# Transformer block: masked attention beside a top-2 mixture-of-experts feed-forward network

A Trainium2 kernel in raw Bass, and a series of changes to it. Each change is traced through the code, then its result is given.

The front end takes the eight batches in turn. Vector normalises, tensor forms the query, key, value and gate products, scalar and vector split queries and keys into two `F32R` parts, and sync stores these to `q_stack` and `k_stack`. Vector then ranks the tokens per expert, and gpsimd scatters the normalised rows into `slot_x`. Attention runs sixteen groups per batch: score maxima go through the two `bD` banks, scores through `bA`, exponentials into the two halves of `probs`, and products with `v_aug` accumulate in `bPV` over eight groups. Turns 2 to 5 also run two experts each, stored to `slot_y`; gpsimd gathers those rows and vector adds them to `acc`. Semaphores order the engines against each other: `s_d` and `s_dd` count the `bD` steps, `s_exp` and `s_pv` the exponentials and products, `s_slot` the memset of `ones` and the `slot_y` stores.

## The inputs

The reference program's inputs, by name, type and shape:

~~~text
L0_attn_x: float32 [8, 512, 128]
L0_attn_wq_w: float32 [128, 128]
L0_attn_wq_b: float32 [128]
L0_attn_wk_w: float32 [128, 128]
L0_attn_wk_b: float32 [128]
L0_attn_wv_w: float32 [128, 128]
L0_attn_wv_b: float32 [128]
L0_attn_wo_w: float32 [128, 128]
L0_attn_wo_b: float32 [128]
L0_ffn_gate_w: float32 [128, 8]
L0_ffn_c_fc: float32 [8, 128, 512]
L0_ffn_fc_bias: float32 [8, 1, 512]
L0_ffn_c_proj: float32 [8, 512, 128]
L0_ffn_proj_bias: float32 [8, 1, 128]
~~~

## The kernel

This version passes the check below.

~~~python
from contextlib import ExitStack
import concourse.bass as bass
from concourse import mybir
from concourse.alu_op_type import AluOpType as ALU
F32 = mybir.dt.float32
F32R = mybir.dt.float32r
I32 = mybir.dt.int32
ACT = mybir.ActivationFunctionType
AX = mybir.AxisListType
P = 128
B, T, C = 8, 512, 128
H, DH = 16, 8
E, TOPK = 8, 2
HID = 4 * C
N = B * T
CAP = int(1.25 * N * TOPK / E)
SLOTS = E * CAP
NT = N // P
TT = T // P
HC = HID // P
ST = CAP // P
SCALE = float(DH) ** -0.5
EPS = 1e-5
MASKED = -float(2 ** 100)
UH = 8
UNITS = H // UH
GROUPS = 2 * TT
GB = UNITS * GROUPS
HALVES = 2 * UNITS
ROWS = 4 * DH
TAIL = 2 * ROWS
MASKROW = TAIL + 4
BIGSLOT = 4.0 * SLOTS
CH = [(0, 512), (512, 512), (1024, 256)]
NCH = len(CH)
KN = TOPK * NT
EXPERTS_FROM, EXPERTS_TO = 2, 6
assert 2 * (EXPERTS_TO - EXPERTS_FROM) == E
N_CONST = 13
WR_DMAS, LOAD_DMAS, ZERO_DMAS = 4, 5, 4
D_FIRST = (GROUPS + 4) * TT
D_TURN = GB * TT + 4
D_EXPERTS = 2 * 2 * NCH
D_EXPERTS_FROM = D_FIRST + EXPERTS_FROM * D_TURN + D_TURN
class Count:
    def __init__(self, base=0):
        self.base, self.local, self.turn, self.per = base, 0, None, 0
    def enter(self, turn, per):
        self.base, self.local = self.base + self.local, 0
        self.turn, self.per = turn, per
    def leave(self, turns):
        assert self.local == self.per, (self.local, self.per)
        self.base, self.local, self.turn = self.base + turns * self.per, 0, None
    def step(self, k=1):
        self.local += k
    def least(self, k=0):
        return self.base + self.local + k
    def value(self, k=0):
        if self.turn is None:
            return self.least(k)
        return self.turn * self.per + self.least(k)
def build(nc, x, wq, wk, wv, gate, wo, bq, bk, bv, bo, c_fc, fcb, c_proj, pjb, ident_d, prefix_d, keys_d, tail_d, out):
    with ExitStack() as ctx:
        def sb(name, shape, dt=F32):
            return ctx.enter_context(nc.sbuf_tensor(name, shape, dt))
        def ps(name):
            return ctx.enter_context(nc.psum_tensor(name, [P, 512], F32))
        def sem(name):
            return ctx.enter_context(nc.semaphore(name))
        q_stack = nc.dram_tensor("q_stack", [B, H * ROWS, T], F32, kind="Internal").ap()
        k_stack = nc.dram_tensor("k_stack", [B, H * ROWS, T], F32, kind="Internal").ap()
        mask_row = nc.dram_tensor("mask_row", [B, T], F32, kind="Internal").ap()
        slot_x = nc.dram_tensor("slot_x", [SLOTS, C], F32, kind="Internal").ap()
        slot_y = nc.dram_tensor("slot_y", [SLOTS, C], F32, kind="Internal").ap()
        ident = sb("ident", [P, P])
        prefix = sb("prefix", [P, P])
        ones = sb("ones", [P, P])
        keys = sb("keys", [P, 2 * E])
        tail = sb("tail", [P, 3])
        wq_s, wk_s, wo_s = sb("wq_s", [C, C]), sb("wk_s", [C, C]), sb("wo_s", [C, C])
        wvg_s = sb("wvg_s", [C, C + E])
        bq_s, bk_s = sb("bq_s", [C, 1]), sb("bk_s", [C, 1])
        bv_s, bo_s = sb("bv_s", [P, C]), sb("bo_s", [P, C])
        acc = sb("acc", [P, NT, C])
        xn_all = sb("xn_all", [P, NT, C])
        v_all = sb("v_all", [P, NT, C])
        K = [sb(f"K{u}", [P, UH, T], F32R) for u in range(UNITS)]
        Q = [sb(f"Q{u}", [P, UH // 2, T], F32R) for u in range(UNITS)]
        zeros4 = sb("zeros4", [4, 2, T], F32R)
        probs = sb("probs", [P, 8, T])
        v_aug = sb("v_aug", [P, TT, H, 32])
        nmax = [sb(f"nmax{q}", [P, TT, 4]) for q in range(2)]
        nmhl = [sb(f"nmhl{q}", [P, TT, 4, 2], F32R) for q in range(2)]
        nmT = [sb(f"nmT{q}", [8, T], F32R) for q in range(2)]
        pv_s = sb("pv_s", [P, T])
        rsum = sb("rsum", [P, TT, 4, 2])
        attn = sb("attn", [P, TT, C])
        attnT = sb("attnT", [C, T])
        hid = sb("hid", [P, HC, CAP])
        xe = sb("xe", [P, ST, C])
        xeT = sb("xeT", [C, CAP])
        ye = sb("ye", [P, ST, C])
        wfc = [sb(f"wfc{q}", [C, HID]) for q in range(2)]
        wpj = [sb(f"wpj{q}", [P, HC, C]) for q in range(2)]
        fcb_s = [sb(f"fcb{q}", [P, HC]) for q in range(2)]
        pjb_s = [sb(f"pjb{q}", [P, C]) for q in range(2)]
        hid_f = hid[:, :, :].rearrange("p a b -> p (a b)")
        parts = {(w, q): hid_f[:, (2 * w + q) * 2 * T:(2 * w + q + 1) * 2 * T].rearrange("p (s t) -> p s t", s=2)
                 for w in range(2) for q in range(2)}
        xst = [xe[:, TT * q:TT * (q + 1), :] for q in range(2)]
        xT = [xeT[:, T * q:T * (q + 1)] for q in range(2)]
        stats = [sb(f"stats{q}", [P, TT, 6]) for q in range(2)]
        mv = [sb(f"mv{q}", [P, TT, 2]) for q in range(2)]
        var = [sb(f"var{q}", [P, TT]) for q in range(2)]
        std = [sb(f"std{q}", [P, TT]) for q in range(2)]
        rstd = [sb(f"rstd{q}", [P, TT]) for q in range(2)]
        mrow = [sb(f"mrow{q}", [1, T], F32R) for q in range(2)]
        logit = sb("logit", [P, NT, E])
        r_eq = sb("r_eq", [P, NT, E])
        r_key = sb("r_key", [P, NT, E])
        top = sb("top", [P, TOPK, NT])
        kmax = sb("kmax", [P, NT])
        hot = sb("hot", [P, KN, E])
        scan = sb("scan", [P, KN, E])
        rank = sb("rank", [P, KN, E])
        r_at = sb("r_at", [P, KN])
        r_base = sb("r_base", [P, KN])
        keep = sb("keep", [P, KN])
        gap = sb("gap", [P, NT])
        prob = sb("prob", [P, KN])
        wgt = sb("wgt", [P, KN])
        slot_f = sb("slot_f", [P, KN])
        put_f = sb("put_f", [P, KN])
        put_i = sb("put_i", [P, KN], I32)
        get_i = sb("get_i", [P, KN], I32)
        bA = [ps(f"bA{n}") for n in range(4)]
        bD = [ps(f"bD{n}") for n in range(2)]
        bPV = ps("bPV")
        bX = ps("bX")
        s_const = sem("s_const")
        s_fill = sem("s_fill")
        s_rows = sem("s_rows")
        s_xin = [sem("s_xin0"), sem("s_xin1")]
        s_var = sem("s_var")
        s_std = sem("s_std")
        s_xn = sem("s_xn")
        s_copy = sem("s_copy")
        s_tp = sem("s_tp")
        s_xT = sem("s_xT")
        s_qk = sem("s_qk")
        s_hi = sem("s_hi")
        s_lo = sem("s_lo")
        s_vg = sem("s_vg")
        s_ve = sem("s_ve")
        s_mask = sem("s_mask")
        s_wr = [sem("s_wr0"), sem("s_wr1")]
        s_hot = sem("s_hot")
        s_rank = sem("s_rank")
        s_gap = sem("s_gap")
        s_gexp = sem("s_gexp")
        s_route = sem("s_route")
        s_put = sem("s_put")
        s_chain = sem("s_chain")
        s_load = [[sem(f"s_load{u}{q}") for q in range(2)] for u in range(UNITS)]
        s_st = sem("s_st")
        s_exp = sem("s_exp")
        s_pv = sem("s_pv")
        s_pvo = sem("s_pvo")
        s_d = sem("s_d")
        s_dd = sem("s_dd")
        s_nm = sem("s_nm")
        s_nt = sem("s_nt")
        s_ne = sem("s_ne")
        s_nq = [sem("s_nq0"), sem("s_nq1")]
        s_vaug = sem("s_vaug")
        s_w = [sem("s_w0"), sem("s_w1")]
        s_xe = sem("s_xe")
        s_up = sem("s_up")
        s_ge = sem("s_ge")
        s_zero = sem("s_zero")
        s_slot = sem("s_slot")
        s_get = [sem(f"s_get{n}") for n in range(4)]
        s_comb = sem("s_comb")
        s_out = sem("s_out")
        x_v = x.rearrange("(n p) c -> p n c", p=P)
        out_v = out.rearrange("(n p) c -> p n c", p=P)
        slot_x_v = slot_x.rearrange("(e s p) c -> e p s c", s=ST, p=P)
        slot_y_v = slot_y.rearrange("(e s p) c -> e p s c", s=ST, p=P)
        def rows(t, b, k=0, n=TT):
            return t[:, bass.ds(b * TT + k, n), :]
        def wait(eng, s, value):
            if not isinstance(value, int) or value > 0:
                eng.wait_ge(s, value)
        def each_batch(eng, step):
            for q in range(2):
                step(q, q)
            with eng.Fori(1, B // 2) as i:
                for q in range(2):
                    step(i * 2 + q, q)
        def each_turn(eng, counts, turn):
            for start, end, experts in ((0, EXPERTS_FROM, False), (EXPERTS_FROM, EXPERTS_TO, True)):
                with eng.Fori(start, end) as b:
                    for c, per, more in counts:
                        c.enter(b - start if start else b, per + more * experts)
                    turn(b, experts, False)
                for c, _, _ in counts:
                    c.leave(end - start)
            for b in range(EXPERTS_TO, B):
                turn(b, False, b == B - 1)
        block = ctx.enter_context(nc.Block())
        @block.sync
        def _(sp):
            for t, src in ((ident, ident_d), (wq_s, wq), (wk_s, wk), (bq_s, bq), (bk_s, bk), (tail, tail_d),
                           (prefix, prefix_d), (keys, keys_d), (wo_s, wo)):
                sp.dma_start(t[:], src).then_inc(s_const, 16)
            sp.dma_start(wvg_s[:, 0:C], wv).then_inc(s_const, 16)
            sp.dma_start(wvg_s[:, C:C + E], gate).then_inc(s_const, 16)
            sp.dma_start(bv_s[:], bv.to_broadcast([P, C])).then_inc(s_const, 16)
            sp.dma_start(bo_s[:], bo.to_broadcast([P, C])).then_inc(s_const, 16)
            def load_x(b, q):
                sp.dma_start(rows(acc, b), rows(x_v, b)).then_inc(s_xin[q], 16)
            def write_stacks(b, q):
                sp.wait_ge(s_lo, b * 2 + 2)
                pq = parts[0, q].rearrange("p s t -> p (s t)")
                pk = parts[1, q]
                dq = q_stack[b].rearrange("(c r s) t -> c r (s t)", r=2, s=2)
                dk = k_stack[b].rearrange("(c s) t -> c s t", s=4)
                sp.dma_start(dq, pq[:, None, :].to_broadcast([P, 2, 2 * T])).then_inc(s_wr[q], 16)
                for s in range(2):
                    sp.dma_start(dk[:, 2 * s:2 * s + 2, :], pk[:, s:s + 1, :].to_broadcast([P, 2, T])).then_inc(s_wr[q], 16)
                sp.wait_ge(s_mask, b + 1)
                sp.dma_start(mask_row[bass.ds(b, 1), :], mrow[q][:].bitcast(F32)).then_inc(s_wr[q], 16)
            load_x(0, 0)
            load_x(1, 1)
            with sp.Fori(0, B // 2 - 1) as i:
                for q in range(2):
                    sp.wait_ge(s_xn, i * 2 + q + 1)
                    load_x(i * 2 + q + 2, q)
                    write_stacks(i * 2 + q, q)
            for q in range(2):
                write_stacks(B - 2 + q, q)
            def load_quad(b, u, q):
                pair0 = u * (UH // 2) + 2 * q
                qs = q_stack[b].rearrange("(pair r) t -> r pair t", r=2 * ROWS)
                ks = k_stack[b].rearrange("(pair e r) t -> e r pair t", e=2, r=ROWS)
                kd = K[u][:, 4 * q:4 * q + 4, :].bitcast(F32).rearrange("p (pair e) t -> p e pair t", e=2)
                sp.dma_start(Q[u][0:2 * ROWS, 2 * q:2 * q + 2, :].bitcast(F32), qs[:, pair0:pair0 + 2, :]).then_inc(s_load[u][q], 16)
                for e in range(2):
                    sp.dma_start(kd[e * ROWS:(e + 1) * ROWS, e, :, :], ks[e, :, pair0:pair0 + 2, :]
                                 ).then_inc(s_load[u][q], 16)
                sp.dma_start(K[u][MASKROW:MASKROW + 1, 4 * q:4 * q + 4, :].bitcast(F32),
                             mask_row[bass.ds(b, 1), None, :].to_broadcast([1, 4, T])).then_inc(s_load[u][q], 16)
                sp.dma_start(Q[u][TAIL:TAIL + 4, 2 * q:2 * q + 2, :].bitcast(F32), zeros4[:].bitcast(F32)).then_inc(s_load[u][q], 16)
            def max_rows(u, q, m):
                sp.wait_ge(s_ne, m + 1)
                for pair in range(2):
                    sp.dma_start(Q[u][TAIL:TAIL + 4, 2 * q + pair, :].bitcast(F32),
                                 nmT[q][4 * pair:4 * pair + 4, :].bitcast(F32)).then_inc(s_nq[q], 16)
            sp.wait_ge(s_rows, 1)
            for q in range(2):
                sp.wait_ge(s_wr[q], B // 2 * WR_DMAS * 16)
            for u in range(UNITS):
                for q in range(2):
                    load_quad(0, u, q)
            for q in range(2):
                max_rows(0, q, q)
            def load_rows(e):
                sp.dma_start(xe[:], slot_x_v[e]).then_inc(s_xe, 16)
            def load_experts(b):
                e = b * 2 - 2 * EXPERTS_FROM
                sp.wait_ge(s_put, KN * 16)
                load_rows(e)
                for q in range(2):
                    sp.dma_start(wfc[q][:], c_fc[e + q]).then_inc(s_w[q], 16)
                    sp.dma_start(wpj[q][:], c_pj_v[e + q]).then_inc(s_w[q], 16)
                    sp.dma_start(fcb_s[q][:], fcb[e + q]).then_inc(s_w[q], 16)
                    sp.dma_start(pjb_s[q][:], pjb[e + q].to_broadcast([P, C])).then_inc(s_w[q], 16)
            def experts(b):
                for q in range(2):
                    e = b * 2 - 2 * EXPERTS_FROM + q
                    before = (b - EXPERTS_FROM) * (D_TURN + D_EXPERTS) + D_EXPERTS_FROM + q * 2 * NCH
                    if q == 0:
                        sp.wait_ge(s_dd, before + NCH)
                        load_rows(e + 1)
                    sp.wait_ge(s_dd, before + 2 * NCH)
                    sp.dma_start(slot_y_v[e], ye[:]).then_inc(s_slot, 16)
            c_pj_v = c_proj.rearrange("e (h p) c -> e p h c", p=P)
            def turn(b, with_experts, last):
                if with_experts:
                    load_experts(b)
                through = b * (4 * GB)
                m = b * HALVES + 2
                max_rows(1, 0, m)
                if last:
                    max_rows(1, 1, m + 1)
                    return
                sp.wait_ge(s_st, through + 4 * 4)
                load_quad(b + 1, 0, 0)
                sp.wait_ge(s_st, through + 4 * 8)
                load_quad(b + 1, 0, 1)
                max_rows(1, 1, m + 1)
                sp.wait_ge(s_st, through + 4 * 12)
                load_quad(b + 1, 1, 0)
                max_rows(0, 0, m + 2)
                sp.wait_ge(s_st, through + 4 * 16)
                load_quad(b + 1, 1, 1)
                max_rows(0, 1, m + 3)
                if with_experts:
                    experts(b)
            each_turn(sp, [], turn)
            for b in range(B):
                sp.wait_ge(s_comb, b + 1)
                sp.dma_start(rows(out_v, b), rows(acc, b)).then_inc(s_out, 16)
            sp.wait_ge(s_out, B * 16)
        @block.gpsimd
        def _(pool):
            nc.gpsimd.memset(probs[:], 0.0).then_inc(s_fill, 1)
            pool.wait_ge(s_fill, 1)
            per = SLOTS * C // P // ZERO_DMAS
            pz = probs[:].rearrange("p a b -> p (a b)")
            for h in range(ZERO_DMAS):
                pool.dma_start(slot_x.rearrange("(p h r) c -> h p (r c)", p=P, h=ZERO_DMAS)[h], pz[:, 0:per]
                               ).then_inc(s_zero, 16)
            for t in (K[0], Q[0], K[1], Q[1]):
                nc.gpsimd.memset(t[:].bitcast(F32), 0.0).then_inc(s_fill, 1)
            nc.gpsimd.memset(v_aug[:], 0.0).then_inc(s_fill, 1)
            nc.gpsimd.memset(zeros4[:].bitcast(F32), 0.0).then_inc(s_fill, 1)
            pool.wait_ge(s_const, N_CONST * 16)
            def front(b, q):
                pool.wait_ge(s_xn, b + 1)
                nc.gpsimd.tensor_copy(rows(xn_all, b), xst[q])
                nc.gpsimd.tensor_tensor(rows(acc, b), rows(acc, b), bo_s[:, None, :].to_broadcast([P, TT, C]),
                                        ALU.add).then_inc(s_copy, 1)
            each_batch(pool, front)
            pool.wait_ge(s_route, 1)
            pool.wait_ge(s_copy, B)
            pool.wait_ge(s_zero, ZERO_DMAS * 16)
            for k in range(TOPK):
                for n in range(NT):
                    col = k * NT + n
                    pool.indirect_dma_start(slot_x, bass.IndirectOffsetOnAxis(ap=put_i[:, col:col + 1], axis=0),
                                            xn_all[:, n, :], None, bounds_check=SLOTS - 1, oob_is_err=False
                                            ).then_inc(s_put, 16)
            pool.wait_ge(s_slot, E * 16 + 16)
            for b in range(B):
                if b >= 4:
                    pool.wait_ge(s_comb, b - 3)
                for k in range(TOPK):
                    for n in range(TT):
                        col = k * NT + b * TT + n
                        pool.indirect_dma_start(xn_all[:, (b % 4) * 2 * TT + k * TT + n, :], None, slot_y,
                                                bass.IndirectOffsetOnAxis(ap=get_i[:, col:col + 1], axis=0),
                                                bounds_check=SLOTS - 1, oob_is_err=False).then_inc(s_get[b % 4], 16)
            for n in range(4):
                pool.wait_ge(s_get[n], (B // 4) * TOPK * TT * 16)
        @block.scalar
        def _(act):
            def high(b, q):
                wait(act, s_wr[q], (b - q) * (WR_DMAS * 16 // 2))
                for w, bias in ((0, bq_s), (1, bk_s)):
                    act.wait_ge(s_qk, b * 2 + w + 1)
                    nc.scalar.activation(parts[w, q][:, 0, :].bitcast(F32R), bA[2 + w][:], ACT.Identity, bias=bias[:]
                                         ).then_inc(s_hi, 1)
            def front(b, q):
                act.wait_ge(s_var, b + 1)
                nc.scalar.activation(std[q][:], var[q][:], ACT.Sqrt).then_inc(s_std, 1)
                act.wait_ge(s_tp, b + 1)
                wait(act, s_vg, (b - 1) * 2)
                wait(act, s_mask, b - 1)
                nc.scalar.copy(xT[q], bA[q][:]).then_inc(s_xT, 1)
                if not isinstance(b, int) or b > 0:
                    high(b - 1, 1 - q)
            act.wait_ge(s_const, N_CONST * 16)
            each_batch(act, front)
            high(B - 1, 1)
            act.wait_ge(s_gap, 1)
            nc.scalar.activation(gap[:], gap[:], ACT.Exp).then_inc(s_gexp, 1)
            act.wait_ge(s_zero, ZERO_DMAS * 16)
            def maxima(m, q, k):
                act.wait_ge(s_nt, m + 1)
                wait(act, s_nq[q], k * 32)
                nc.scalar.copy(nmT[q][:], bX[0:8, :]).then_inc(s_ne, 1)
            def group(b, g):
                n = b * GB + g
                for h in range(4):
                    act.wait_ge(s_st, n * 4 + h + 1)
                    if h == 0:
                        wait(act, s_pv, n - 1)
                    nc.scalar.activation(probs[:, (g % 2) * 4 + h, :], bA[h][:], ACT.Exp, scale=SCALE).then_inc(s_exp, 1)
                if g % 4 == 0:
                    m = b * HALVES + g // 4 + 1
                    maxima(m, (g // 4 + 1) % 2, b * 2 + (g // 4 + 1) // 2)
            def sums(unit):
                act.wait_ge(s_pv, (unit + 1) * GROUPS)
                nc.scalar.copy(pv_s[:], bPV[:]).then_inc(s_pvo, 1)
            def experts(b):
                for q in range(2):
                    e = b * 2 - 2 * EXPERTS_FROM + q
                    for hc in range(HC):
                        for c, (c0, w) in enumerate(CH):
                            k = hc * NCH + c
                            act.wait_ge(s_up, e * (HC * NCH) + k + 1)
                            nc.scalar.activation(hid[:, hc, c0:c0 + w], bA[k % 4][:, 0:w], ACT.Gelu,
                                                 bias=fcb_s[q][:, hc:hc + 1]).then_inc(s_ge, 1)
            maxima(0, 0, 0)
            for g in range(4):
                group(0, g)
            def turn(b, with_experts, last):
                for g in range(4, GB):
                    if last and g == 12:
                        for h in range(4):
                            act.wait_ge(s_st, (b * GB + g) * 4 + h + 1)
                            if h == 0:
                                act.wait_ge(s_pv, b * GB + g - 1)
                            nc.scalar.activation(probs[:, (g % 2) * 4 + h, :], bA[h][:], ACT.Exp, scale=SCALE
                                                 ).then_inc(s_exp, 1)
                    else:
                        group(b, g)
                    if g == 8:
                        sums(b * UNITS)
                if last:
                    sums(b * UNITS + 1)
                    return
                for g in range(4):
                    group(b + 1, g)
                    if g == 0:
                        sums(b * UNITS + 1)
                if with_experts:
                    experts(b)
            each_turn(act, [], turn)
        @block.vector
        def _(dve):
            chain = [0]
            def link(ins):
                ins.then_inc(s_chain, 1)
                chain[0] += 1
                dve.wait_ge(s_chain, chain[0])
            F = 3
            def norm(b, q):
                dve.wait_ge(s_xin[q], (b - q) * 8 + 16)
                for k in range(TT):
                    last = nc.vector.bn_stats(stats[q][:, k, :], rows(acc, b, k, 1).rearrange("p n c -> p (n c)"))
                last.then_inc(s_chain, 1)
                dve.wait_ge(s_chain, b * F + 1)
                nc.vector.memset(var[q][:], 0.0)
                for k in range(TT):
                    last = nc.vector.bn_aggr(mv[q][:, k, :], stats[q][:, k, :])
                last.then_inc(s_chain, 1)
                dve.wait_ge(s_chain, b * F + 2)
                nc.vector.tensor_scalar(var[q][:], mv[q][:, :, 1], EPS, None, ALU.add).then_inc(s_var, 1)
                dve.wait_ge(s_std, b + 1)
                nc.vector.reciprocal(rstd[q][:], std[q][:]).then_inc(s_chain, 1)
                dve.wait_ge(s_chain, b * F + 3)
                wait(dve, s_tp, b - 1)
                wait(dve, s_copy, b - 1)
                for k in range(TT):
                    last = nc.vector.tensor_scalar(xst[q][:, k, :], rows(acc, b, k, 1).rearrange("p n c -> p (n c)"),
                                                   mv[q][:, k, 0:1], rstd[q][:, k:k + 1], ALU.subtract, ALU.mult)
                last.then_inc(s_xn, 1)
            def late(b, q):
                for w, bias in ((0, bq_s), (1, bk_s)):
                    dve.wait_ge(s_hi, b * 2 + w + 1)
                    nc.vector.scalar_tensor_tensor(out=parts[w, q][:, 1, :].bitcast(F32R), in0=bA[2 + w][:], scalar=bias[:],
                                                   in1=parts[w, q][:, 0, :], op0=ALU.add, op1=ALU.subtract).then_inc(s_lo, 1)
                nc.vector.tensor_scalar(mrow[q][:], xT[q][0:1, :], 0.0, MASKED, ALU.is_equal, ALU.mult).then_inc(s_mask, 1)
                for h in range(2):
                    dve.wait_ge(s_vg, b * 2 + h + 1)
                    pv = bD[h][:, 0:2 * (C + E)].rearrange("p (n c) -> p n c", n=2)
                    nc.vector.tensor_tensor(rows(v_all, b, 2 * h, 2), pv[:, :, 0:C], bv_s[:, None, :].to_broadcast([P, 2, C]),
                                            ALU.add)
                    nc.vector.tensor_copy(rows(logit, b, 2 * h, 2), pv[:, :, C:C + E]).then_inc(s_ve, 1)
            def front(b, q):
                norm(b, q)
                if not isinstance(b, int) or b > 0:
                    late(b - 1, 1 - q)
            nc.vector.memset(ones[:], 1.0).then_inc(s_slot, 16)
            dve.wait_ge(s_const, N_CONST * 16)
            each_batch(dve, front)
            late(B - 1, 1)
            chain[0] = B * F
            dve.wait_ge(s_fill, 7)
            for u in range(UNITS):
                kt = K[u][TAIL:P, :, :].rearrange("p (pair e) t -> p e pair t", e=2)
                for e in range(2):
                    nc.vector.tensor_scalar(kt[:, e], kt[:, e].bitcast(F32), tail[TAIL:P, e:e + 1], None, ALU.add)
                nc.vector.tensor_scalar(Q[u][TAIL:P, :, :], Q[u][TAIL:P, :, :].bitcast(F32), tail[TAIL:P, 2:3], None, ALU.add)
            for q in range(2):
                va = v_aug[:].rearrange("p j (u r) c -> p (j u) r c", u=UNITS)
                last = nc.vector.memset(va[:, :, 4 * q:4 * q + 4, 16 + q], 1.0)
            last.then_inc(s_rows, 1)
            lg = logit[:]
            hot_k = hot[:].rearrange("p (k n) e -> p k n e", k=TOPK)
            wide = [P, NT, E]
            dve.wait_ge(s_ve, 2 * B)
            for k in range(TOPK):
                link(nc.vector.tensor_reduce(top[:, k, :], lg, AX.X, ALU.max))
                link(nc.vector.tensor_tensor(r_eq[:], lg, top[:, k, :, None].to_broadcast(wide), ALU.is_equal))
                link(nc.vector.tensor_tensor(r_key[:], r_eq[:], keys[:, None, 0:E].to_broadcast(wide), ALU.mult))
                link(nc.vector.tensor_reduce(kmax[:], r_key[:], AX.X, ALU.max))
                ins = nc.vector.tensor_tensor(hot_k[:, k], r_key[:], kmax[:, :, None].to_broadcast(wide), ALU.is_equal)
                if k == TOPK - 1:
                    ins.then_inc(s_hot, 1)
                else:
                    link(ins)
                    link(nc.vector.scalar_tensor_tensor(out=lg, in0=hot_k[:, k], scalar=MASKED, in1=lg, op0=ALU.mult,
                                                        op1=ALU.add))
            nc.vector.tensor_tensor(gap[:], top[:, 1, :], top[:, 0, :], ALU.subtract).then_inc(s_gap, 1)
            dve.wait_ge(s_rank, 1)
            total = bPV[:].rearrange("p (n e) -> p n e", e=E)
            for e in range(E):
                ins = nc.vector.tensor_tensor_scan(scan[:, :, e], ones[:, 0:KN], total[:, :, e], 0.0, ALU.mult, ALU.add)
            link(ins)
            link(nc.vector.tensor_tensor(scan[:], scan[:], total, ALU.subtract))
            link(nc.vector.tensor_tensor(rank[:], scan[:], bX[:].rearrange("p (n e) -> p n e", e=E), ALU.add))
            dve.wait_ge(s_hot, 1)
            link(nc.vector.tensor_tensor(rank[:], rank[:], hot[:], ALU.mult))
            nc.vector.tensor_reduce(r_at[:], rank[:], AX.X, ALU.add)
            link(nc.vector.tensor_tensor(scan[:], hot[:], keys[:, None, E:2 * E].to_broadcast([P, KN, E]), ALU.mult))
            nc.vector.tensor_reduce(r_base[:], scan[:], AX.X, ALU.add)
            link(nc.vector.tensor_scalar(keep[:], r_at[:], float(CAP), None, ALU.is_lt))
            link(nc.vector.tensor_tensor(slot_f[:], r_at[:], keep[:], ALU.mult))
            link(nc.vector.tensor_tensor(slot_f[:], slot_f[:], r_base[:], ALU.add))
            nc.vector.tensor_copy(get_i[:], slot_f[:])
            link(nc.vector.tensor_scalar(put_f[:], keep[:], -BIGSLOT, BIGSLOT, ALU.mult, ALU.add))
            link(nc.vector.tensor_tensor(put_f[:], put_f[:], slot_f[:], ALU.add))
            nc.vector.tensor_copy(put_i[:], put_f[:]).then_inc(s_route, 1)
            dve.wait_ge(s_gexp, 1)
            link(nc.vector.tensor_scalar(kmax[:], gap[:], 1.0, None, ALU.add))
            link(nc.vector.reciprocal(prob[:, 0:NT], kmax[:]))
            link(nc.vector.tensor_tensor(prob[:, NT:KN], prob[:, 0:NT], gap[:], ALU.mult))
            link(nc.vector.tensor_tensor(wgt[:], prob[:], keep[:], ALU.mult))
            d = Count()
            own = Count()
            own.step(chain[0])
            def chained(ins):
                ins.then_inc(s_chain, 1)
                own.step()
                dve.wait_ge(s_chain, own.value())
            def bank():
                return bD[d.least() % 2]
            def take():
                dve.wait_ge(s_d, d.value(1))
            def scores_max(s):
                q, head = (s // 4) % 2, s % 4
                for k in range(TT):
                    take()
                    nc.vector.tensor_reduce(nmax[q][:, k, head:head + 1], bank()[:], AX.X, ALU.max, negate=True
                                            ).then_inc(s_dd, 1)
                    d.step()
                if head == 3:
                    dve.wait_ge(s_dd, d.value())
                    chained(nc.vector.tensor_copy(nmhl[q][:, :, :, 0], nmax[q][:]))
                    nc.vector.tensor_tensor(nmhl[q][:, :, :, 1], nmax[q][:], nmhl[q][:, :, :, 0].bitcast(F32), ALU.subtract
                                            ).then_inc(s_nm, 1)
            def fill_v(b):
                wait(dve, s_pv, b * GB)
                va = v_aug[:].rearrange("p j (u r) c -> p (j u) r c", u=UNITS)
                vs = rows(v_all, b).rearrange("p j (u r c) -> p (j u) r c", u=UNITS, c=DH)
                for q in range(2):
                    last = nc.vector.tensor_copy(va[:, :, 4 * q:4 * q + 4, DH * q:DH * (q + 1)], vs[:, :, 4 * q:4 * q + 4, :])
                last.then_inc(s_vaug, 1)
            def normalise(u):
                take()
                src = bank()[:].rearrange("p (k c) -> p k c", c=P)
                sums = bank()[:].rearrange("p (kg c) -> p kg c", c=32)[:, :, 2 * DH:2 * DH + 2]
                chained(nc.vector.reciprocal(rsum[:].rearrange("p k g q -> p (k g) q"), sums))
                for q in range(2):
                    o = attn[:, :, u * 64 + q * 32:u * 64 + (q + 1) * 32].rearrange("p k (g c) -> p k g c", c=DH)
                    i0 = src.rearrange("p k (g c) -> p k g c", c=32)[:, :, :, DH * q:DH * (q + 1)]
                    last = nc.vector.tensor_tensor(o, i0, rsum[:, :, :, q:q + 1].to_broadcast([P, TT, 4, DH]), ALU.mult)
                last.then_inc(s_dd, 1)
                d.step()
            def take_attnT():
                take()
                nc.vector.tensor_copy(attnT[:], bank()[:]).then_inc(s_dd, 1)
                d.step()
            def take_out(b):
                take()
                nc.vector.tensor_tensor(rows(acc, b), bank()[:].rearrange("p (k c) -> p k c", c=C), rows(acc, b), ALU.add
                                        ).then_inc(s_dd, 1)
                d.step()
            def experts(b):
                for q in range(2):
                    e = b * 2 - 2 * EXPERTS_FROM + q
                    for (c0, w) in CH:
                        take()
                        nc.vector.tensor_copy(xeT[:, c0:c0 + w], bank()[:, 0:w]).then_inc(s_dd, 1)
                        d.step()
                    dve.wait_ge(s_slot, e * 16 + 16)
                    for (c0, w) in CH:
                        take()
                        k0, nk = c0 // P, w // P
                        nc.vector.tensor_tensor(ye[:, k0:k0 + nk, :], bank()[:, 0:w].rearrange("p (k c) -> p k c", c=C),
                                                pjb_s[q][:, None, :].to_broadcast([P, nk, C]), ALU.add).then_inc(s_dd, 1)
                        d.step()
            def combine(b):
                dve.wait_ge(s_get[b % 4], (b // 4 + 1) * TOPK * TT * 16)
                for k in range(TOPK):
                    for n in range(TT):
                        t, col = b * TT + n, k * NT + b * TT + n
                        last = nc.vector.scalar_tensor_tensor(out=acc[:, t, :], in0=xn_all[:, (b % 4) * 2 * TT + k * TT + n, :],
                                                              scalar=wgt[:, col:col + 1], in1=acc[:, t, :], op0=ALU.mult,
                                                              op1=ALU.add)
                    if k == 0:
                        chained(last)
                last.then_inc(s_comb, 1)
            def group(b, g, last=False, first=False):
                if not last or g < GROUPS:
                    scores_max(g % GROUPS)
                if g == 0:
                    fill_v(b)
                if g == 1 and not first:
                    normalise(1)
                if g == 2 and not first:
                    take_attnT()
                if g == 3 and not first:
                    take_out(b - 1)
                if g == GROUPS + 1:
                    normalise(0)
            for s in range(GROUPS):
                scores_max(s)
            for g in range(4):
                group(0, g, first=True)
            def turn(b, with_experts, last):
                for g in range(4, GB):
                    group(b, g, last)
                    if last and g >= GB - (B - 2):
                        combine(g - (GB - (B - 2)))
                if last:
                    normalise(1)
                    take_attnT()
                    take_out(b)
                    return
                for g in range(4):
                    group(b + 1, g)
                if with_experts:
                    experts(b)
            each_turn(dve, [(d, D_TURN, D_EXPERTS), (own, HALVES + UNITS, 0)], turn)
            dve.wait_ge(s_dd, d.value())
            for b in range(B - 2, B):
                combine(b)
        @block.tensor
        def _(pe):
            def products(b, q):
                pe.wait_ge(s_xT, b + 1)
                for w, weights in ((0, wq_s), (1, wk_s)):
                    wait(pe, s_lo, b * 2 - 1 + w)
                    nc.tensor.matmul(bA[2 + w][:], weights[:], xT[q], start=True, stop=True).then_inc(s_qk, 1)
                for h in range(2):
                    wait(pe, s_ve, b * 2 - 1 + h)
                    for n in range(2):
                        k = 2 * h + n
                        last = nc.tensor.matmul(bD[h][:, n * (C + E):(n + 1) * (C + E)], xT[q][:, k * P:(k + 1) * P], wvg_s[:],
                                                start=True, stop=True)
                    last.then_inc(s_vg, 1)
            def front(b, q):
                pe.wait_ge(s_xn, b + 1)
                wait(pe, s_xT, b - 1)
                for k in range(TT):
                    last = nc.tensor.transpose(bA[q][:, k * P:(k + 1) * P], xst[q][:, k, :], ident[:])
                last.then_inc(s_tp, 1)
                if not isinstance(b, int) or b > 0:
                    products(b - 1, 1 - q)
            pe.wait_ge(s_const, N_CONST * 16)
            each_batch(pe, front)
            products(B - 1, 1)
            pe.wait_ge(s_hot, 1)
            hot_f = hot[:].rearrange("p n e -> p (n e)")
            nc.tensor.matmul(bX[:], prefix[:], hot_f, start=True, stop=True)
            nc.tensor.matmul(bPV[:], ones[:], hot_f, start=True, stop=True).then_inc(s_rank, 1)
            d = Count()
            def free():
                if d.turn is not None or d.least() >= 2:
                    pe.wait_ge(s_dd, d.value(-1))
                return bD[d.least() % 2]
            def done(ins):
                ins.then_inc(s_d, 1)
                d.step()
            def scores_for_max(b, u, s):
                q = s // 4
                if s % 4 == 0:
                    pe.wait_ge(s_load[u][q], b * (LOAD_DMAS * 16) + LOAD_DMAS * 16)
                for k in range(TT):
                    done(nc.tensor.matmul(free()[:], Q[u][:, s // 2, k * P:(k + 1) * P], K[u][:, s, :], start=True, stop=True))
            def maxima(m, q):
                pe.wait_ge(s_nm, m + 1)
                wait(pe, s_ne, m)
                for k in range(TT):
                    last = nc.tensor.transpose(bX[0:8, k * P:(k + 1) * P],
                                               nmhl[q][:, k, :, :].rearrange("p h s -> p (h s)").bitcast(F32), ident[:])
                last.then_inc(s_nt, 1)
            def scores(b, g):
                n = b * GB + g
                u, q, j = g // GROUPS, (g % GROUPS) // 4, g % 4
                if j == 0:
                    pe.wait_ge(s_nq[q], (b * UNITS + u) * 32 + 32)
                for h in range(4):
                    wait(pe, s_exp, n * 4 - 3 + h)
                    nc.tensor.matmul(bA[h][:], K[u][:, 4 * q + h, j * P:(j + 1) * P], Q[u][:, 2 * q + h // 2, :],
                                     start=True, stop=True).then_inc(s_st, 1)
            def with_v(b, g):
                n = b * GB + g
                u, q, j = g // GROUPS, (g % GROUPS) // 4, g % 4
                pe.wait_ge(s_exp, n * 4 + 4)
                if g == 0:
                    pe.wait_ge(s_vaug, b + 1)
                if g % GROUPS == 0:
                    wait(pe, s_pvo, b * UNITS + u)
                for h in range(4):
                    last = nc.tensor.matmul(bPV[32 * h:32 * h + 32, :], v_aug[:, j, u * UH + 4 * q + h, :],
                                            probs[:, (g % 2) * 4 + h, :], start=(g % GROUPS == 0),
                                            stop=(g % GROUPS == GROUPS - 1))
                last.then_inc(s_pv, 1)
            def turned(src, n=TT):
                to = free()
                for k in range(n):
                    last = nc.tensor.transpose(to[:, k * P:(k + 1) * P], src(k), ident[:])
                done(last)
            def output_sums(b, u):
                pe.wait_ge(s_pvo, b * UNITS + u + 1)
                turned(lambda k: pv_s[:, k * P:(k + 1) * P])
            def project():
                pe.wait_ge(s_dd, d.value())
                to = free()
                for k in range(TT):
                    last = nc.tensor.matmul(to[:, k * P:(k + 1) * P], attnT[:, k * P:(k + 1) * P], wo_s[:], start=True,
                                            stop=True)
                done(last)
            def attn_turned():
                pe.wait_ge(s_dd, d.value(-TT))
                turned(lambda k: attn[:, k, :])
            def group(b, g, last=False, first=False):
                scores(b, g)
                if g < GROUPS:
                    scores_for_max(b, 1, g)
                elif not last:
                    scores_for_max(b + 1, 0, g - GROUPS)
                if g > 0:
                    with_v(b, g - 1)
                elif not first:
                    with_v(b - 1, GB - 1)
                if g % 4 == 0 and not (last and g == 3 * 4):
                    maxima(b * HALVES + g // 4 + 1, (g // 4 + 1) % 2)
                if g == 1 and not first:
                    output_sums(b - 1, 1)
                if g == 2 and not first:
                    attn_turned()
                if g == 3 and not first:
                    project()
                if g == GROUPS + 1:
                    output_sums(b, 0)
            def experts(b):
                pe.wait_ge(s_exp, b * (4 * GB) + 4 * (GB + 4))
                for q in range(2):
                    e = b * 2 - 2 * EXPERTS_FROM + q
                    pe.wait_ge(s_xe, e * 16 + 16)
                    chunks = []
                    for (c0, w) in CH:
                        turned(lambda k: xe[:, c0 // P + k, :], w // P)
                        chunks.append(d.value())
                    pe.wait_ge(s_w[q], b * 64 - (EXPERTS_FROM - 1) * 64)
                    for hc in range(HC):
                        for c, (c0, w) in enumerate(CH):
                            k = hc * NCH + c
                            if hc == 0:
                                pe.wait_ge(s_dd, chunks[c])
                            if k >= 4:
                                pe.wait_ge(s_ge, e * (HC * NCH) + k - 3)
                            nc.tensor.matmul(bA[k % 4][:, 0:w], wfc[q][:, hc * P:(hc + 1) * P], xeT[:, c0:c0 + w], start=True,
                                             stop=True).then_inc(s_up, 1)
                    pe.wait_ge(s_ge, e * (HC * NCH) + HC * NCH)
                    for (c0, w) in CH:
                        to = free()
                        for k in range(w // P):
                            for hc in range(HC):
                                last = nc.tensor.matmul(to[:, k * P:(k + 1) * P], hid[:, hc, c0 + k * P:c0 + (k + 1) * P],
                                                        wpj[q][:, hc, :], start=(hc == 0), stop=(hc == HC - 1))
                        done(last)
            pe.wait_ge(s_ve, 2 * B)
            pe.wait_ge(s_rows, 1)
            for s in range(GROUPS):
                scores_for_max(0, 0, s)
                if s == 4:
                    pe.wait_ge(s_route, 1)
                    maxima(0, 0)
            pe.wait_ge(s_xT, B)
            pe.wait_ge(s_lo, 2 * B)
            for g in range(4):
                group(0, g, first=True)
            def turn(b, with_experts, last):
                for g in range(4, GB):
                    group(b, g, last)
                if last:
                    with_v(b, GB - 1)
                    output_sums(b, 1)
                    pe.wait_ge(s_dd, d.value())
                    turned(lambda k: attn[:, k, :])
                    project()
                    return
                for g in range(4):
                    group(b + 1, g)
                if with_experts:
                    experts(b)
            each_turn(pe, [(d, D_TURN, D_EXPERTS)], turn)
def kernel(L0_attn_x, L0_attn_wq_w, L0_attn_wq_b, L0_attn_wk_w, L0_attn_wk_b, L0_attn_wv_w, L0_attn_wv_b, L0_attn_wo_w,
           L0_attn_wo_b, L0_ffn_gate_w, L0_ffn_c_fc, L0_ffn_fc_bias, L0_ffn_c_proj, L0_ffn_proj_bias):
    import numpy as np
    import concourse.bacc as bacc
    from concourse.bass_utils import run_bass_kernel_spmd
    def turned(w):
        return np.ascontiguousarray(np.asarray(w).T)
    tail = np.zeros((P, 3), np.float32)
    tail[TAIL:TAIL + 2, 0] = 1.0
    tail[TAIL + 2:TAIL + 4, 1] = 1.0
    tail[MASKROW, 2] = 1.0
    keys = np.concatenate([E - np.arange(E), CAP * np.arange(E)]).astype(np.float32)
    ins = {
        "x": np.asarray(L0_attn_x).reshape(N, C),
        "wq": turned(L0_attn_wq_w), "wk": turned(L0_attn_wk_w), "wv": turned(L0_attn_wv_w),
        "gate": np.asarray(L0_ffn_gate_w), "wo": turned(L0_attn_wo_w),
        "bq": np.asarray(L0_attn_wq_b).reshape(C, 1), "bk": np.asarray(L0_attn_wk_b).reshape(C, 1),
        "bv": np.asarray(L0_attn_wv_b).reshape(1, C), "bo": np.asarray(L0_attn_wo_b).reshape(1, C),
        "c_fc": np.asarray(L0_ffn_c_fc),
        "fcb": np.ascontiguousarray(np.asarray(L0_ffn_fc_bias).reshape(E, HC, P).transpose(0, 2, 1)),
        "c_proj": np.asarray(L0_ffn_c_proj), "pjb": np.asarray(L0_ffn_proj_bias),
        "ident": np.eye(P, dtype=np.float32),
        "prefix": np.triu(np.ones((P, P), np.float32), 1),
        "keys": np.tile(keys, (P, 1)),
        "tail": tail,
    }
    nc = bacc.Bacc("TRN2", target_bir_lowering=False, num_devices=1)
    arrays, args = {}, []
    for name, a in ins.items():
        a = np.ascontiguousarray(a)
        arrays[f"in_{name}"] = a
        args.append(nc.dram_tensor(f"in_{name}", a.shape, mybir.dt.from_np(a.dtype), kind="ExternalInput").ap())
    out = nc.dram_tensor("out_0", [N, C], F32, kind="ExternalOutput").ap()
    build(nc, *args, out)
    r = run_bass_kernel_spmd(nc, [arrays], core_ids=[0])
    return r.results[0]["out_0"].reshape(B, T, C)
~~~

## The check

Each version is built for the chip and then run in the instruction-level simulator with its race detector on. The run must end, and the outputs must be finite and agree with the reference within bounds. A version can fail by a data race (a PSUM bank conflict among them), a semaphore race, a deadlock, NaN or inf, wrong values, a read of memory that it has not written, or a refusal by the build. The simulator fills memory that was never written with NaN and refuses most reads of bytes that still belong to an earlier tile.

## Change 1, to the kernel above

~~~diff
--- before.py
+++ after.py
@@ -341,7 +341,7 @@
                     pool.indirect_dma_start(slot_x, bass.IndirectOffsetOnAxis(ap=put_i[:, col:col + 1], axis=0),
                                             xn_all[:, n, :], None, bounds_check=SLOTS - 1, oob_is_err=False
                                             ).then_inc(s_put, 16)
-            pool.wait_ge(s_slot, E * 16 + 16)
+            pool.wait_ge(s_slot, E * 16)
             for b in range(B):
                 if b >= 4:
                     pool.wait_ge(s_comb, b - 3)
@@ -416,7 +416,7 @@
                                                  ).then_inc(s_exp, 1)
                     else:
                         group(b, g)
-                    if g == 8:
+                    if g == GROUPS:
                         sums(b * UNITS)
                 if last:
                     sums(b * UNITS + 1)
@@ -473,7 +473,7 @@
                 norm(b, q)
                 if not isinstance(b, int) or b > 0:
                     late(b - 1, 1 - q)
-            nc.vector.memset(ones[:], 1.0).then_inc(s_slot, 16)
+            nc.vector.memset(ones[:], 1.0)
             dve.wait_ge(s_const, N_CONST * 16)
             each_batch(dve, front)
             late(B - 1, 1)
@@ -586,7 +586,7 @@
                         take()
                         nc.vector.tensor_copy(xeT[:, c0:c0 + w], bank()[:, 0:w]).then_inc(s_dd, 1)
                         d.step()
-                    dve.wait_ge(s_slot, e * 16 + 16)
+                    dve.wait_ge(s_slot, e * 16)
                     for (c0, w) in CH:
                         take()
                         k0, nk = c0 // P, w // P
~~~

The change removes the `s_slot` increment from the memset of `ones`, lowers both waits on `s_slot` by 16, and writes `GROUPS` for 8 in the scalar engine's turn. Two things are to be checked: whether every reader of `ones` is still ordered behind its memset, and whether each wait on `s_slot` still stands for the `slot_y` stores that must have finished.

`nc.vector.memset(ones[:], 1.0)` is the vector engine's first instruction. `ones` has two readers: the matmul into `bPV`, behind `pe.wait_ge(s_hot, 1)`, and the `tensor_tensor_scan` calls. No wait on `s_slot` stands before either; the first vector wait on it is in `experts`, later than both. `s_hot` is raised behind eight `norm` calls and many `s_chain` waits in the same in-order queue. The Trainium skill, "VectorE: DVE Perf Modes", states that one intervening vector instruction already removes the stale read it measured. Both readers stay ordered without the increment.

`s_slot` now has one source, the eight stores from `ye`, 16 each. gpsimd's `E * 16` is 128, the full total. Before writing `ye` for expert `e`, vector waits for `e * 16`. Store `e` is issued only after `s_dd` counts those very writes, so only stores 0 to `e - 1` can have added, and the count means all have landed. Expert 0 waits for 0 and has no earlier store. `GROUPS` equals 8, so `sums` stays where it was.

Verdict: it passes the check.

Result: the version passed the check.

## Change 2, to the kernel above

~~~diff
--- before.py
+++ after.py
@@ -341,7 +341,7 @@
                     pool.indirect_dma_start(slot_x, bass.IndirectOffsetOnAxis(ap=put_i[:, col:col + 1], axis=0),
                                             xn_all[:, n, :], None, bounds_check=SLOTS - 1, oob_is_err=False
                                             ).then_inc(s_put, 16)
-            pool.wait_ge(s_slot, E * 16 + 16)
+            pool.wait_ge(s_slot, E * 16)
             for b in range(B):
                 if b >= 4:
                     pool.wait_ge(s_comb, b - 3)
~~~

The change lowers the gpsimd wait on `s_slot` before the gathers from `E * 16 + 16` to `E * 16`. Two things are to be checked: whether the wait in `experts` on the vector engine counts the same sources of `s_slot` as before, and whether `s_slot` at `E * 16` means that all `E` stores to `slot_y` have landed.

`s_slot` gets 16 from `nc.vector.memset(ones[:], 1.0).then_inc(s_slot, 16)` and 16 from each store `sp.dma_start(slot_y_v[e], ye[:])`. The vector engine keeps `dve.wait_ge(s_slot, e * 16 + 16)`. Store `e` is issued only after `s_dd` counts the last write of `ye` for expert `e`, so this value is the memset plus stores 0 to `e - 1`. `ye` is still protected.

The memset and eight stores make 144. gpsimd now waits for 128, which is 16 plus seven stores, reached when expert 6 has landed. The same 128, `7 * 16 + 16`, releases the vector engine to begin writing `ye` for expert 7, so the eighth store has not been issued.

gpsimd goes straight on: batches 0 to 3 have no `s_comb` wait, so 32 gathers of 128 rows stand behind this wait alone. Rows 8960 to 10239 of `slot_y` are expert 7's, and the missing store is their only writer. Until that store lands, every gathered index in that range brings never-written NaN into `xn_all`, from where `combine` would add it to `acc`.

Verdict: it produces NaN or inf.

Result: the version produced NaN or inf.

~~~text
NonfiniteError: slot_y has 1024 nan elements, 6.25% of the runs that the gather moves
~~~

## Change 3, to the kernel above

~~~diff
--- before.py
+++ after.py
@@ -416,7 +416,7 @@
                                                  ).then_inc(s_exp, 1)
                     else:
                         group(b, g)
-                    if g == 8:
+                    if g == GROUPS:
                         sums(b * UNITS)
                 if last:
                     sums(b * UNITS + 1)
@@ -605,10 +605,10 @@
                         chained(last)
                 last.then_inc(s_comb, 1)
             def group(b, g, last=False, first=False):
+                if g == 2:
+                    fill_v(b)
                 if not last or g < GROUPS:
                     scores_max(g % GROUPS)
-                if g == 0:
-                    fill_v(b)
                 if g == 1 and not first:
                     normalise(1)
                 if g == 2 and not first:
@@ -676,11 +676,11 @@
             def done(ins):
                 ins.then_inc(s_d, 1)
                 d.step()
-            def scores_for_max(b, u, s):
+            def scores_for_max(b, u, s, first, n):
                 q = s // 4
-                if s % 4 == 0:
+                if s % 4 == 0 and first == 0:
                     pe.wait_ge(s_load[u][q], b * (LOAD_DMAS * 16) + LOAD_DMAS * 16)
-                for k in range(TT):
+                for k in range(first, first + n):
                     done(nc.tensor.matmul(free()[:], Q[u][:, s // 2, k * P:(k + 1) * P], K[u][:, s, :], start=True, stop=True))
             def maxima(m, q):
                 pe.wait_ge(s_nm, m + 1)
@@ -689,13 +689,12 @@
                     last = nc.tensor.transpose(bX[0:8, k * P:(k + 1) * P],
                                                nmhl[q][:, k, :, :].rearrange("p h s -> p (h s)").bitcast(F32), ident[:])
                 last.then_inc(s_nt, 1)
-            def scores(b, g):
-                n = b * GB + g
+            def scores(b, g, first, n):
                 u, q, j = g // GROUPS, (g % GROUPS) // 4, g % 4
-                if j == 0:
+                if j == 0 and first == 0:
                     pe.wait_ge(s_nq[q], (b * UNITS + u) * 32 + 32)
-                for h in range(4):
-                    wait(pe, s_exp, n * 4 - 3 + h)
+                for h in range(first, first + n):
+                    wait(pe, s_exp, (b * GB + g) * 4 - 3 + h)
                     nc.tensor.matmul(bA[h][:], K[u][:, 4 * q + h, j * P:(j + 1) * P], Q[u][:, 2 * q + h // 2, :],
                                      start=True, stop=True).then_inc(s_st, 1)
             def with_v(b, g):
@@ -719,8 +718,8 @@
             def output_sums(b, u):
                 pe.wait_ge(s_pvo, b * UNITS + u + 1)
                 turned(lambda k: pv_s[:, k * P:(k + 1) * P])
-            def project():
-                pe.wait_ge(s_dd, d.value())
+            def project(since=TT):
+                pe.wait_ge(s_dd, d.value(-since))
                 to = free()
                 for k in range(TT):
                     last = nc.tensor.matmul(to[:, k * P:(k + 1) * P], attnT[:, k * P:(k + 1) * P], wo_s[:], start=True,
@@ -730,15 +729,20 @@
                 pe.wait_ge(s_dd, d.value(-TT))
                 turned(lambda k: attn[:, k, :])
             def group(b, g, last=False, first=False):
-                scores(b, g)
-                if g < GROUPS:
-                    scores_for_max(b, 1, g)
-                elif not last:
-                    scores_for_max(b + 1, 0, g - GROUPS)
-                if g > 0:
-                    with_v(b, g - 1)
+                def ahead(k, n):
+                    if g < GROUPS:
+                        scores_for_max(b, 1, g, k, n)
+                    elif not last:
+                        scores_for_max(b + 1, 0, g - GROUPS, k, n)
+                ahead(0, 2)
+                if g >= 2:
+                    with_v(b, g - 2)
                 elif not first:
-                    with_v(b - 1, GB - 1)
+                    with_v(b - 1, GB - 2 + g)
+                ahead(2, 1)
+                scores(b, g, 0, 2)
+                ahead(3, 1)
+                scores(b, g, 2, 2)
                 if g % 4 == 0 and not (last and g == 3 * 4):
                     maxima(b * HALVES + g // 4 + 1, (g // 4 + 1) % 2)
                 if g == 1 and not first:
@@ -779,7 +783,7 @@
             pe.wait_ge(s_ve, 2 * B)
             pe.wait_ge(s_rows, 1)
             for s in range(GROUPS):
-                scores_for_max(0, 0, s)
+                scores_for_max(0, 0, s, 0, TT)
                 if s == 4:
                     pe.wait_ge(s_route, 1)
                     maxima(0, 0)
@@ -791,11 +795,12 @@
                 for g in range(4, GB):
                     group(b, g, last)
                 if last:
+                    with_v(b, GB - 2)
                     with_v(b, GB - 1)
                     output_sums(b, 1)
                     pe.wait_ge(s_dd, d.value())
                     turned(lambda k: attn[:, k, :])
-                    project()
+                    project(0)
                     return
                 for g in range(4):
                     group(b + 1, g)
~~~

The change runs `with_v` two groups behind, interleaves split `scores` and `scores_for_max`, moves `fill_v` to group 2, and gives `project` a lagged wait. Two things are to be checked: whether every wait on `s_pv` can be met and covers the last reads of `probs` and `v_aug` and writes of `bPV`, and whether `project`'s count on `s_dd` covers the copy into `attnT`.

Let n be `b * GB + g`. Tensor group n issues `with_v` of n − 2 before its `scores`. The exponentials of n await `s_pv` at n − 1, exactly that call, the last reader of their half of `probs`. `sums(b * UNITS)` follows scalar group 8 and awaits 16b + 8: `with_v(b, 7)`, which carries `stop`, comes in tensor group 9 before `output_sums`. `with_v(b, 8)` awaits `s_pvo` before restarting `bPV`. `fill_v(b)` awaits 16b, whose last call, `with_v(b - 1, 15)`, stands in tensor group 1. In group 2 the tensor engine reaches the `s_vaug` wait after two `ahead` steps, which need only banks drained in vector group 1; `fill_v` precedes vector's `scores_max`, so no circle forms. The last turn adds calls 14 and 15, reaching the 128 of the final `sums`.

Between `attn_turned` in group 2 and `project` in group 3 lie four `ahead` steps. `d.value(-since)` with `TT` = 4 is thus the count through the turned step, and `take_attnT` raises `s_dd` to it. In the last turn no step lies between, and `project(0)` awaits all.

Verdict: it passes the check.

Result: the version passed the check.
